# Block placement for the on-chip transpose shared between two engines, with the scan pass's schedule moved one step later

A Trainium2 kernel in raw Bass, reviewed for correctness before it was run.

## The reference

~~~python
import numpy as np
import jax
import jax.numpy as jnp
def _softmax(x, axis=-1):
    return jax.nn.softmax(x, axis=axis)
def _gelu(x):
    return jax.nn.gelu(x, approximate=True)
def _silu(x):
    return jax.nn.silu(x)
def _sigmoid(x):
    return jax.nn.sigmoid(x)
def _layernorm(x, axis=-1, eps=1e-05):
    m = jnp.mean(x, axis=axis, keepdims=True)
    v = jnp.var(x, axis=axis, keepdims=True)
    return (x - m) / jnp.sqrt(v + eps)
def _scatter_add(tgt, idx, src, axis=0):
    return tgt.at[idx].add(src)
def _segment_sum(src, seg, n):
    return jax.ops.segment_sum(src, seg, n)
kernel_name = 'mk_macaron_d1_jaxref_r4_948a5a'
def setup_inputs(seed: int=0):
    np.random.seed(seed)
    _w = jnp.asarray
    def _L0_attn_setup():
        import jax, jax.numpy as jnp
        import numpy as np
        B, T, D, K = (4, 512, 512, 4)
        LN_EPS = 1e-05
        def _gated_scan(lam, z):
            b, t, d = z.shape
            k = lam.shape[0]
            a = jnp.broadcast_to(lam.astype(z.dtype), (b, t, d, k))
            zb = jnp.broadcast_to(z[..., None], (b, t, d, k))
            def combine(c1, c2):
                a1, b1 = c1
                a2, b2 = c2
                return (a1 * a2, b2 + a2 * b1)
            _, m = jax.lax.associative_scan(combine, (a, zb), axis=1)
            return m
        key = jax.random.key(seed)
        k_x, k_w = jax.random.split(key, 2)
        x = jax.random.normal(k_x, (B, T, D), dtype=jnp.float32)
        W = jax.random.normal(k_w, (D, D), dtype=jnp.float32) / np.sqrt(D)
        lam0 = jnp.asarray([0.999, 0.99, 0.9, 0.999], dtype=jnp.float32)
        lam_logit = jnp.log(lam0 / (1.0 - lam0))
        eta = jnp.asarray([1.0, 1.0, 1.0, 0.1], dtype=jnp.float32)
        gamma = jnp.ones((D,), dtype=jnp.float32)
        beta = jnp.zeros((D,), dtype=jnp.float32)
        return {'x': x, 'W': W, 'lam_logit': lam_logit, 'eta': eta, 'gamma': gamma, 'beta': beta}
    _L0_attn_in = _L0_attn_setup()
    def _L0_ffn_setup():
        import jax, jax.numpy as jnp
        import numpy as np
        DIM_IN = 512
        DIM_HIDDEN = 2048
        key = jax.random.key(seed)
        k_x, k_g, k_u, k_d = jax.random.split(key, 4)
        s_in = 1.0 / np.sqrt(DIM_IN)
        s_hid = 1.0 / np.sqrt(DIM_HIDDEN)
        x = jax.random.normal(k_x, (4, 512, DIM_IN), dtype=jnp.float32)
        w_gate = jax.random.uniform(k_g, (DIM_HIDDEN, DIM_IN), jnp.float32, -s_in, s_in)
        w_up = jax.random.uniform(k_u, (DIM_HIDDEN, DIM_IN), jnp.float32, -s_in, s_in)
        w_down = jax.random.uniform(k_d, (DIM_IN, DIM_HIDDEN), jnp.float32, -s_hid, s_hid)
        return {'x': x, 'w_gate': w_gate, 'w_up': w_up, 'w_down': w_down}
    _L0_ffn_in = _L0_ffn_setup()
    _d = {'L0_attn_x': _L0_attn_in['x'], 'L0_attn_W': _L0_attn_in['W'], 'L0_attn_lam_logit': _L0_attn_in['lam_logit'], 'L0_attn_eta': _L0_attn_in['eta'], 'L0_attn_gamma': _L0_attn_in['gamma'], 'L0_attn_beta': _L0_attn_in['beta'], 'L0_ffn_w_gate': _L0_ffn_in['w_gate'], 'L0_ffn_w_up': _L0_ffn_in['w_up'], 'L0_ffn_w_down': _L0_ffn_in['w_down']}
    _x0 = _d['L0_attn_x']
    _d['L0_attn_x'] = jax.random.normal(jax.random.fold_in(jax.random.key(seed), 1), (4, 512, 512), dtype=_x0.dtype)
    del _x0
    return _d
def reference(L0_attn_x, L0_attn_W, L0_attn_lam_logit, L0_attn_eta, L0_attn_gamma, L0_attn_beta, L0_ffn_w_gate, L0_ffn_w_up, L0_ffn_w_down):
    def _L0_attn_ref(x, W, lam_logit, eta, gamma, beta):
        import jax, jax.numpy as jnp
        import numpy as np
        B, T, D, K = (4, 512, 512, 4)
        LN_EPS = 1e-05
        def _gated_scan(lam, z):
            b, t, d = z.shape
            k = lam.shape[0]
            a = jnp.broadcast_to(lam.astype(z.dtype), (b, t, d, k))
            zb = jnp.broadcast_to(z[..., None], (b, t, d, k))
            def combine(c1, c2):
                a1, b1 = c1
                a2, b2 = c2
                return (a1 * a2, b2 + a2 * b1)
            _, m = jax.lax.associative_scan(combine, (a, zb), axis=1)
            return m
        lam = jax.nn.sigmoid(lam_logit)
        z = jnp.einsum('btd,ed->bte', x, W)
        m = _gated_scan(lam, z)
        h = z + jnp.einsum('btdk,k->btd', m, eta)
        mu = jnp.mean(h, axis=-1, keepdims=True)
        var = jnp.mean(jnp.square(h - mu), axis=-1, keepdims=True)
        return gamma * (h - mu) * jax.lax.rsqrt(var + LN_EPS) + beta
    def _L0_ffn_ref(x, w_gate, w_up, w_down):
        import jax, jax.numpy as jnp
        import numpy as np
        DIM_IN = 512
        DIM_HIDDEN = 2048
        gate = jnp.einsum('bsd,hd->bsh', x, w_gate)
        up = jnp.einsum('bsd,hd->bsh', x, w_up)
        gated = jax.nn.silu(gate) * up
        return jnp.einsum('bsh,dh->bsd', gated, w_down)
    x = L0_attn_x
    x = x + 0.5 * _L0_ffn_ref(_layernorm(x, axis=-1), L0_ffn_w_gate, L0_ffn_w_up, L0_ffn_w_down)
    x = x + _L0_attn_ref(_layernorm(x, axis=-1), L0_attn_W, L0_attn_lam_logit, L0_attn_eta, L0_attn_gamma, L0_attn_beta)
    x = x + 0.5 * _L0_ffn_ref(_layernorm(x, axis=-1), L0_ffn_w_gate, L0_ffn_w_up, L0_ffn_w_down)
    return x
_drawn_inputs = setup_inputs
def setup_inputs(seed=0):
    import zlib
    import numpy as np
    out = dict(_drawn_inputs(seed))
    spreads = {'L0_attn_gamma': (1.0, 0.2), 'L0_attn_beta': (0.0, 0.1)}
    factors = {}
    for name, (base, spread) in spreads.items():
        noise = np.random.default_rng([zlib.crc32(name.encode()), seed]).standard_normal(out[name].shape)
        drawn = base * np.exp(spread * noise) if base else spread * noise
        out[name] = jnp.asarray(drawn.astype(out[name].dtype))
    for name, factor in factors.items():
        out[name] = (out[name] * factor).astype(out[name].dtype)
    return out
~~~

## The kernel before

This version passed the check below.

~~~python
from collections import namedtuple
from contextlib import ExitStack
import concourse.bass as bass
from concourse import mybir
F32 = mybir.dt.float32
F32R = mybir.dt.float32r
ALU = mybir.AluOpType
ACT = mybir.ActivationFunctionType
P = 128
EPS = 1e-5
Step = namedtuple("Step", "p odd t tp beside s sp tile f0 f done last")
def macaron_kernel(nc, x_in, w_ffn_in, w_scan_in, lam_logit_in, eta_in, gamma_in, beta_in, out):
    tiles, tokens, D = x_in.shape
    H = w_ffn_in.shape[0] * P
    K = lam_logit_in.shape[0]
    DT = D // P
    ST = tokens // P
    HT = H // P
    GU = 2 * DT * P
    LAST = HT - 1
    passes = 2 * tiles
    LN, PRE, SCAN, POST = 2, 1, 5, 10
    WARM = 24
    SQ = 32
    assert tokens == 512 and D == 512 and DT == ST == 4 and HT == 16 and tiles == 4 and K == 4
    with ExitStack() as ctx:
        def sb(name, shape, dt=F32):
            return ctx.enter_context(nc.sbuf_tensor(name, shape, dt))
        def sem(name):
            return ctx.enter_context(nc.semaphore(name))
        w_ffn = sb("w_ffn", [P, HT, GU + D])
        w_scan = sb("w_scan", [P, DT * P])
        w_scan_hi = sb("w_scan_hi", [P, DT * P], F32R)
        w_scan_lo = sb("w_scan_lo", [P, DT * P], F32R)
        gu_hi = sb("gu_hi", [P, 2, GU], F32R)
        gu_lo = sb("gu_lo", [P, 2, GU], F32R)
        dn_hi = sb("dn_hi", [P, 2, D], F32R)
        dn_lo = sb("dn_lo", [P, 2, D], F32R)
        xt_hi = sb("xt_hi", [P, 2, DT, tokens], F32R)
        xt_lo = sb("xt_lo", [P, 2, DT, tokens], F32R)
        hid = sb("hid", [P, 2, tokens])
        hid_hi = sb("hid_hi", [P, 2, tokens], F32R)
        hid_lo = sb("hid_lo", [P, 2, tokens], F32R)
        x_tok = sb("x_tok", [P, tiles * ST, D])
        rows = sb("rows", [P, 2, D])
        row_t = sb("row_t", [P, DT, P])
        scan_sum = sb("scan_sum", [P, DT, tokens])
        gamma = sb("gamma", [P, D])
        beta = sb("beta", [P, D])
        ident = sb("ident", [P, P])
        lam = sb("lam", [P, K])
        lam_tmp = sb("lam_tmp", [P, 2, K])
        eta = sb("eta", [P, K])
        minus_half = sb("minus_half", [P, ST])
        ln_stats = sb("ln_stats", [P, ST, 6])
        ln_mv = sb("ln_mv", [P, ST, 2])
        ln_ve = sb("ln_ve", [P, ST])
        ln_rstd = sb("ln_rstd", [P, ST])
        post_stats = sb("post_stats", [P, 6])
        post_mv = sb("post_mv", [P, 2])
        post_ve = sb("post_ve", [P, 1])
        post_rstd = sb("post_rstd", [P, 1])
        def bank(name):
            return ctx.enter_context(nc.psum_tensor(name, [P, 512], F32))
        gate_ps = bank("gate_ps")
        up_ps = bank("up_ps")
        down_ps = [bank(f"down_ps{q}") for q in range(ST)]
        aux_ps = [bank(f"aux_ps{q}") for q in range(2)]
        def by_tile(ps):
            return ps[:, :].rearrange("p (c n) -> p c n", c=DT)
        w_arrived = [sem(f"w_arrived{t}") for t in range(HT)]
        gate0_arrived = sem("gate0_arrived")
        gate0_hi_ready = sem("gate0_hi_ready")
        gate0_lo_ready = sem("gate0_lo_ready")
        last_down_done = sem("last_down_done")
        x0_arrived = [sem(f"x0_arrived{s}") for s in range(ST)]
        x_arrived = [sem(f"x_arrived{b}") for b in range(tiles)]
        lam_arrived = sem("lam_arrived")
        rows_arrived = sem("rows_arrived")
        w_scan_arrived = sem("w_scan_arrived")
        stored = sem("stored")
        ident_zero = sem("ident_zero")
        ident_ready = sem("ident_ready")
        exp_done = sem("exp_done")
        lam_steps = sem("lam_steps")
        gu_hi_ready = sem("gu_hi_ready")
        gu_lo_ready = sem("gu_lo_ready")
        dn_hi_ready = sem("dn_hi_ready")
        dn_lo_ready = sem("dn_lo_ready")
        gate_done = sem("gate_done")
        up_done = sem("up_done")
        down_done = sem("down_done")
        silu_done = sem("silu_done")
        hid_done = sem("hid_done")
        hid_hi_ready = sem("hid_hi_ready")
        hid_lo_ready = sem("hid_lo_ready")
        y_added = sem("y_added")
        ln_mv_done = sem("ln_mv_done")
        ln_ve_done = sem("ln_ve_done")
        ln_rstd_done = sem("ln_rstd_done")
        row_ready = sem("row_ready")
        turned = sem("turned")
        xt_hi_ready = sem("xt_hi_ready")
        xt_lo_ready = sem("xt_lo_ready")
        w_scan_hi_ready = sem("w_scan_hi_ready")
        w_scan_lo_ready = sem("w_scan_lo_ready")
        z_done = sem("z_done")
        z_bank_free = sem("z_bank_free")
        scan_steps = sem("scan_steps")
        scan_sum_ready = sem("scan_sum_ready")
        turned_back = sem("turned_back")
        post_mv_done = sem("post_mv_done")
        post_ve_done = sem("post_ve_done")
        post_rstd_done = sem("post_rstd_done")
        post_steps = sem("post_steps")
        def wait(eng, semaphore, n):
            if isinstance(n, int) and n <= 0:
                return
            eng.wait_ge(semaphore, n)
        def ln_count(f):
            return f - ST + 3
        def walk(eng, step, unroll_first=False, unroll_pre=False):
            def run(t, count, beside, p, odd, tile, f, done, last=False, unroll=False):
                def pair(t, s, tp, n):
                    for u in range(n):
                        step(Step(p, odd, t + u, (tp + u) % 2, beside, s + u, u % 2, tile, f,
                                  f + s + u, done, last))
                if count <= 2 or unroll:
                    for s in range(0, count, 2):
                        pair(t + s, s, t % 2, min(2, count - s))
                else:
                    with eng.Fori(0, count // 2) as k:
                        pair(2 * k + t, 2 * k, t % 2, 2)
            def one_pass(p, odd, kind, tile, f, done, final=False):
                plain = dict(p=p, odd=odd, tile=tile, f=f, done=done)
                first = dict(plain, unroll=unroll_first and isinstance(p, int) and p == 0)
                if kind == "scan":
                    run(0, PRE, "", **first)
                    run(PRE, ST, "pre", unroll=unroll_pre, **plain)
                    run(SCAN, DT, "scan", **plain)
                    run(SCAN + DT, POST - SCAN - DT, "", **plain)
                    for s in range(ST + 1):
                        step(Step(p, odd, POST + s, (POST + s) % 2, "post", s, s % 2, tile, f + ST,
                                  f + ST + s, done, False))
                    run(LAST, 1, "", last=final, **plain)
                else:
                    run(0, LN, "", **first)
                    if kind == "ln":
                        run(LN, ST, "ln", **first)
                        run(LN + ST, LAST - 1 - LN - ST, "", **first)
                    else:
                        run(LN, LAST - 1 - LN, "", **first)
                    run(LAST - 1, 1, "", **plain)
                    run(LAST, 1, "", last=final, **plain)
            one_pass(0, 0, "ln", 1, ST, None)
            one_pass(1, 1, "scan", 0, 2 * ST, 0)
            with eng.Fori(1, tiles - 1) as i:
                one_pass(2 * i, 0, "ln", i + 1, 12 * i + 4, i)
                one_pass(2 * i + 1, 1, "scan", i, 12 * i + 8, i - 1)
            one_pass(passes - 2, 0, "scan", tiles - 1, 12 * (tiles - 1) + 4, tiles - 1)
            one_pass(passes - 1, 1, "", None, 12 * tiles, tiles - 2, final=True)
        block = ctx.enter_context(nc.Block())
        @block.sync
        def _(sp):
            x_v = x_in.rearrange("b (s p) d -> b p s d", p=P)
            out_v = out.rearrange("b (s p) d -> b p s d", p=P)
            def load_w(t):
                sp.dma_start(w_ffn[:, t, :], w_ffn_in[t]).then_inc(w_arrived[t], 16)
            def load_x(b):
                sp.dma_start(x_tok[:, b * ST:(b + 1) * ST, :], x_v[b]).then_inc(x_arrived[b], 16)
            def load_w_scan(tile, j):
                wait(sp, w_scan_lo_ready, tile * DT + j)
                sp.dma_start(w_scan[:, :], w_scan_in[j]).then_inc(w_scan_arrived, 16)
            def store(b, p):
                sp.wait_ge(y_added, (p + 1) * ST)
                sp.dma_start(out_v[b], x_tok[:, bass.ds(b * ST, ST), :]).then_inc(stored, 16)
            for s in range(ST):
                sp.dma_start(x_tok[:, s, :], x_v[0, :, s, :]).then_inc(x0_arrived[s], 16)
            sp.dma_start(w_ffn[:, 0, 0:DT * P], w_ffn_in[0, :, 0:DT * P]).then_inc(gate0_arrived, 16)
            sp.dma_start(w_ffn[:, 0, DT * P:GU + D], w_ffn_in[0, :, DT * P:GU + D]).then_inc(w_arrived[0], 16)
            load_w(1)
            load_w(2)
            load_x(1)
            for t in range(3, HT):
                load_w(t)
            for row, row_in, n in ((eta, eta_in, K), (gamma, gamma_in, D), (beta, beta_in, D)):
                sp.dma_start(row[:, :], row_in.rearrange("(o d) -> o d", o=1).to_broadcast([P, n])
                             ).then_inc(rows_arrived, 16)
            for b in range(2, tiles):
                load_x(b)
            for j in range(DT):
                load_w_scan(0, j)
            with sp.Fori(1, tiles - 1) as i:
                store(i - 1, 2 * i)
                with sp.Fori(0, DT) as j:
                    load_w_scan(i, j)
            for j in range(DT):
                load_w_scan(tiles - 1, j)
            store(tiles - 2, passes - 2)
            for q in range(ST):
                sp.wait_ge(y_added, (passes - 1) * ST + q + 1)
                sp.dma_start(out_v[tiles - 1, :, q, :], x_tok[:, (tiles - 1) * ST + q, :]).then_inc(stored, 16)
            sp.wait_ge(stored, 16 * (tiles - 1 + ST))
        @block.scalar
        def _(act):
            def split_gu(p, t, slot, g):
                if isinstance(p, int) and p == 0:
                    act.wait_ge(w_arrived[t], 16)
                wait(act, up_done, g - 1)
                act.copy(gu_hi[:, slot, :], w_ffn[:, t, 0:GU]).then_inc(gu_hi_ready, 1)
            def split_xt(f, slot, s, xt):
                act.wait_ge(turned, f + 1)
                act.copy(xt_hi[:, slot, :, bass.ds(s * P, P)], xt).then_inc(xt_hi_ready, 1)
            def step(c):
                g = c.p * HT + c.t
                if not c.last:
                    last = isinstance(c.t, int) and c.t == LAST
                    if last:
                        split_gu(c.p + 1, 0, (c.tp + 1) % 2, g + 1)
                    else:
                        split_gu(c.p, c.t + 1, (c.tp + 1) % 2, g + 1)
                wait(act, down_done, g - 1)
                act.copy(dn_hi[:, c.tp, :], w_ffn[:, c.t, GU:GU + D]).then_inc(dn_hi_ready, 1)
                act.wait_ge(gate_done, g + 1)
                wait(act, hid_lo_ready, g - 1)
                act.activation(hid[:, c.tp, :], gate_ps[:, :], ACT.Silu).then_inc(silu_done, 1)
                if c.beside == "scan":
                    act.wait_ge(w_scan_arrived, (c.tile * DT + c.s) * 16 + 16)
                    act.copy(w_scan_hi[:, :], w_scan[:, :]).then_inc(w_scan_hi_ready, 1)
                act.wait_ge(hid_done, g + 1)
                wait(act, down_done, g - 1)
                act.copy(hid_hi[:, c.tp, :], hid[:, c.tp, :]).then_inc(hid_hi_ready, 1)
                if c.beside in ("ln", "pre"):
                    split_xt(c.f, 1 - c.odd, c.s, row_t[:, :, :])
                if c.beside == "post" and c.s > 0:
                    split_xt(c.f - 1, 1 - c.odd, c.s - 1, row_t[:, :, :])
            act.dma_start(lam_tmp[:, 0, :], lam_logit_in.rearrange("(o k) -> o k", o=1).to_broadcast([P, K])
                          ).then_inc(lam_arrived, 16)
            act.wait_ge(lam_arrived, 16)
            act.activation(lam_tmp[:, 1, :], lam_tmp[:, 0, :], ACT.Exp, scale=-1.0).then_inc(exp_done, 1)
            act.wait_ge(gate0_arrived, 16)
            act.copy(gu_hi[:, 0, 0:DT * P], w_ffn[:, 0, 0:DT * P]).then_inc(gate0_hi_ready, 1)
            for s in range(ST):
                split_xt(s, 0, s, by_tile(down_ps[s]))
            act.wait_ge(w_arrived[0], 16)
            act.copy(gu_hi[:, 0, DT * P:GU], w_ffn[:, 0, DT * P:GU]).then_inc(gu_hi_ready, 1)
            walk(act, step, unroll_first=True)
        @block.gpsimd
        def _(pool):
            def ln(f, u):
                pool.wait_ge(ln_ve_done, ln_count(f))
                pool.tensor_tensor(ln_rstd[:, u:u + 1], ln_ve[:, u:u + 1], minus_half[:, 0:1], ALU.pow
                                   ).then_inc(ln_rstd_done, 1)
            def post_norm(n):
                pool.wait_ge(post_ve_done, n + 1)
                pool.tensor_tensor(post_rstd[:, :], post_ve[:, :], minus_half[:, 0:1], ALU.pow
                                   ).then_inc(post_rstd_done, 1)
            def split_gu(t, slot, g):
                pool.wait_ge(gu_hi_ready, g + 1)
                pool.tensor_tensor(gu_lo[:, slot, :], w_ffn[:, t, 0:GU], gu_hi[:, slot, :].bitcast(F32),
                                   ALU.subtract).then_inc(gu_lo_ready, 1)
            def step(c):
                g = c.p * HT + c.t
                if c.beside in ("ln", "pre"):
                    ln(c.f, c.sp)
                if c.beside == "post" and c.s < ST:
                    post_norm(c.tile * ST + c.s)
                if not c.last:
                    last = isinstance(c.t, int) and c.t == LAST
                    split_gu(0 if last else c.t + 1, (c.tp + 1) % 2, g + 1)
                pool.wait_ge(dn_hi_ready, g + 1)
                pool.tensor_tensor(dn_lo[:, c.tp, :], w_ffn[:, c.t, GU:GU + D], dn_hi[:, c.tp, :].bitcast(F32),
                                   ALU.subtract).then_inc(dn_lo_ready, 1)
                if c.beside == "post" and c.s < ST:
                    ln(c.f, c.sp)
                if c.beside == "scan":
                    pool.wait_ge(w_scan_hi_ready, c.tile * DT + c.s + 1)
                    pool.tensor_tensor(w_scan_lo[:, :], w_scan[:, :], w_scan_hi[:, :].bitcast(F32),
                                       ALU.subtract).then_inc(w_scan_lo_ready, 1)
            pool.memset(ident[:, :], 0.0).then_inc(ident_zero, 1)
            pool.memset(minus_half[:, :], -0.5).then_inc(ident_zero, 1)
            pool.wait_ge(ident_zero, 2)
            pool.affine_select(out=ident[:, :], in_=ident[:, :], compare_op=ALU.not_equal, fill=1.0, base=0,
                               pattern=[[-1, P]], channel_multiplier=1).then_inc(ident_ready, 1)
            for u in range(0, ST, 2):
                pool.wait_ge(ln_ve_done, u // 2 + 1)
                pool.tensor_tensor(ln_rstd[:, u:u + 2], ln_ve[:, u:u + 2], minus_half[:, u:u + 2], ALU.pow
                                   ).then_inc(ln_rstd_done, 1)
            pool.wait_ge(gate0_hi_ready, 1)
            pool.tensor_tensor(gu_lo[:, 0, 0:DT * P], w_ffn[:, 0, 0:DT * P], gu_hi[:, 0, 0:DT * P].bitcast(F32),
                               ALU.subtract).then_inc(gate0_lo_ready, 1)
            pool.wait_ge(gu_hi_ready, 1)
            pool.tensor_tensor(gu_lo[:, 0, DT * P:GU], w_ffn[:, 0, DT * P:GU],
                               gu_hi[:, 0, DT * P:GU].bitcast(F32), ALU.subtract).then_inc(gu_lo_ready, 1)
            walk(pool, step)
        @block.vector
        def _(dve):
            def stats(f, u, x):
                dve.bn_stats(ln_stats[:, u, :], x)
                dve.drain()
                dve.bn_aggr(ln_mv[:, u, :], ln_stats[:, u, :]).then_inc(ln_mv_done, 1)
                dve.wait_ge(ln_mv_done, f + 1)
                dve.tensor_scalar(ln_ve[:, u:u + 1], ln_mv[:, u, 1:2], EPS, None, ALU.add).then_inc(ln_ve_done, 1)
            def norm(f, u, x, row):
                dve.wait_ge(ln_rstd_done, ln_count(f))
                dve.tensor_scalar(row, x, ln_mv[:, u, 0:1], ln_rstd[:, u:u + 1], ALU.subtract,
                                  ALU.mult).then_inc(row_ready, 1)
            def turn_blocks(f):
                dve.wait_ge(row_ready, f + 1)
                dve.transpose(rows[:, 1, :], rows[:, 0, :])
                dve.drain()
            def place_blocks(f):
                blocks = rows[:, 1, :].rearrange("p (c n) -> p c n", c=DT)
                dve.wait_ge(xt_hi_ready, f)
                for tok in range(0, P, SQ):
                    for feat in range(0, P, SQ):
                        last = dve.tensor_copy(row_t[feat:feat + SQ, :, tok:tok + SQ],
                                               blocks[tok:tok + SQ, :, feat:feat + SQ])
                last.then_inc(turned, 1)
            def split_xt(f, slot, s, xt):
                dve.wait_ge(xt_hi_ready, f + 1)
                dst = bass.ds(s * P, P)
                dve.tensor_tensor(xt_lo[:, slot, :, dst], xt,
                                  xt_hi[:, slot, :, dst].bitcast(F32), ALU.subtract).then_inc(xt_lo_ready, 1)
            def scan(c):
                n = c.tile * DT + c.s
                z = aux_ps[c.sp][:, :]
                total = scan_sum[:, c.s, :]
                def m(k):
                    return dve.tensor_tensor_scan(rows[:, k % 2, :], lam[:, k:k + 1].to_broadcast([P, tokens]),
                                                  z, 0.0, ALU.mult, ALU.add)
                def add(k, to):
                    return dve.scalar_tensor_tensor(total, rows[:, k % 2, :], eta[:, k:k + 1], to, ALU.mult,
                                                    ALU.add)
                dve.wait_ge(rows_arrived, 48)
                dve.drain()
                dve.wait_ge(z_done, n + 1)
                m(0).then_inc(scan_steps, 1)
                m(1).then_inc(scan_steps, 1)
                dve.wait_ge(scan_steps, n * 6 + 1)
                add(0, z).then_inc(scan_steps, 1)
                dve.wait_ge(scan_steps, n * 6 + 3)
                m(2).then_inc(scan_steps, 1)
                add(1, total).then_inc(scan_steps, 1)
                dve.wait_ge(scan_steps, n * 6 + 5)
                m(3).then_inc(z_bank_free, 1)
                add(2, total).then_inc(scan_steps, 1)
                dve.wait_ge(z_bank_free, n + 3)
                dve.wait_ge(scan_steps, n * 6 + 6)
                add(3, total).then_inc(scan_sum_ready, 1)
            def post(c):
                n = c.tile * ST + c.s
                if c.s < ST:
                    x = x_tok[:, c.tile * ST + c.s, :]
                    dve.wait_ge(turned_back, n + 1)
                    dve.bn_stats(post_stats[:, :], aux_ps[c.sp][:, :])
                    dve.drain()
                    dve.bn_aggr(post_mv[:, :], post_stats[:, :]).then_inc(post_mv_done, 1)
                    dve.wait_ge(post_mv_done, n + 1)
                    dve.tensor_scalar(post_ve[:, :], post_mv[:, 1:2], EPS, None, ALU.add).then_inc(post_ve_done, 1)
                if c.s > 0:
                    norm(c.f - 1, 1 - c.sp, x_tok[:, c.tile * ST + c.s - 1, :], rows[:, 0, :])
                    turn_blocks(c.f - 1)
                if c.s < ST:
                    dve.scalar_tensor_tensor(rows[:, 0, :], aux_ps[c.sp][:, :], post_mv[:, 0:1], gamma[:, :],
                                             ALU.subtract, ALU.mult).then_inc(post_steps, 1)
                if c.s > 0:
                    place_blocks(c.f - 1)
                if c.s < ST:
                    dve.wait_ge(post_steps, n * 3 + 1)
                    dve.wait_ge(post_rstd_done, n + 1)
                    dve.scalar_tensor_tensor(rows[:, 0, :], rows[:, 0, :], post_rstd[:, 0:1], beta[:, :],
                                             ALU.mult, ALU.add).then_inc(post_steps, 1)
                    dve.wait_ge(post_steps, n * 3 + 2)
                    dve.tensor_tensor(x, x, rows[:, 0, :], ALU.add).then_inc(post_steps, 1)
                    dve.drain()
                    stats(c.f, c.sp, x)
            def add_y(p, b):
                dve.wait_ge(down_done, (p + 1) * HT)
                for q in range(ST):
                    x = x_tok[:, b * ST + q, :]
                    dve.scalar_tensor_tensor(x, down_ps[q][:, :], 0.5, x, ALU.mult, ALU.add).then_inc(y_added, 1)
            def step(c):
                g = c.p * HT + c.t
                if c.beside == "ln":
                    for b in (1,) if isinstance(c.p, int) and c.p == 0 else range(2, tiles):
                        dve.wait_ge(x_arrived[b], 16)
                if c.beside == "post":
                    post(c)
                if c.beside == "pre":
                    dve.drain()
                if c.beside in ("ln", "pre"):
                    x = x_tok[:, c.tile * ST + c.s, :]
                    stats(c.f, c.sp, x)
                    norm(c.f, c.sp, x, rows[:, 0, :])
                    turn_blocks(c.f)
                    place_blocks(c.f)
                dve.wait_ge(silu_done, g + 1)
                dve.wait_ge(up_done, g + 1)
                dve.tensor_tensor(hid[:, c.tp, :], hid[:, c.tp, :], up_ps[:, :], ALU.mult).then_inc(hid_done, 1)
                dve.wait_ge(hid_hi_ready, g + 1)
                wait(dve, down_done, g - 1)
                dve.tensor_tensor(hid_lo[:, c.tp, :], hid[:, c.tp, :], hid_hi[:, c.tp, :].bitcast(F32),
                                  ALU.subtract).then_inc(hid_lo_ready, 1)
                if isinstance(c.t, int) and c.t == 0 and c.done is not None:
                    add_y(c.p - 1, c.done)
                if c.beside in ("ln", "pre"):
                    split_xt(c.f, 1 - c.odd, c.s, row_t[:, :, :])
                if c.beside == "post" and c.s > 0:
                    split_xt(c.f - 1, 1 - c.odd, c.s - 1, row_t[:, :, :])
                if c.beside == "scan":
                    scan(c)
            dve.memset(post_mv[:, :], 0.0).then_inc(z_bank_free, 1)
            dve.memset(post_ve[:, :], 0.0).then_inc(z_bank_free, 1)
            def first_stats(u):
                for s in (u, u + 1):
                    dve.wait_ge(x0_arrived[s], 16)
                    dve.bn_stats(ln_stats[:, s, :], x_tok[:, s, :])
                dve.drain()
                for s in (u, u + 1):
                    dve.bn_aggr(ln_mv[:, s, :], ln_stats[:, s, :]).then_inc(ln_mv_done, 1)
                dve.wait_ge(ln_mv_done, u + 2)
                dve.tensor_scalar(ln_ve[:, u:u + 2], ln_mv[:, u:u + 2, 1], EPS, None, ALU.add
                                  ).then_inc(ln_ve_done, 1)
            def first_norm(u):
                dve.wait_ge(ln_rstd_done, u // 2 + 1)
                for s in (u, u + 1):
                    dve.tensor_scalar(scan_sum[:, s, :], x_tok[:, s, :], ln_mv[:, s, 0:1], ln_rstd[:, s:s + 1],
                                      ALU.subtract, ALU.mult).then_inc(row_ready, 1)
            for u in range(0, ST, 2):
                first_stats(u)
            for u in range(0, ST, 2):
                first_norm(u)
            for s in range(ST):
                split_xt(s, 0, s, by_tile(down_ps[s]))
            dve.wait_ge(exp_done, 1)
            dve.tensor_scalar(lam_tmp[:, 0, :], lam_tmp[:, 1, :], 1.0, None, ALU.add).then_inc(lam_steps, 1)
            dve.wait_ge(lam_steps, 1)
            dve.reciprocal(lam[:, :], lam_tmp[:, 0, :]).then_inc(lam_steps, 1)
            dve.wait_ge(lam_steps, 2)
            walk(dve, step)
            for q in range(ST):
                x = x_tok[:, (tiles - 1) * ST + q, :]
                dve.wait_ge(last_down_done, q + 1)
                dve.scalar_tensor_tensor(x, down_ps[q][:, :], 0.5, x, ALU.mult, ALU.add).then_inc(y_added, 1)
        @block.tensor
        def _(pe):
            def three(dst, a_hi, a_lo, b_hi, b_lo, start, stop):
                pe.matmul(dst, a_hi, b_hi, start=start, stop=False)
                pe.matmul(dst, a_hi, b_lo, start=False, stop=False)
                return pe.matmul(dst, a_lo, b_hi, start=False, stop=stop)
            def turn(f, row, ps):
                pe.wait_ge(row_ready, f + 1)
                for c in range(DT):
                    last = pe.transpose(ps[:, c * P:(c + 1) * P], row[:, c * P:(c + 1) * P], ident[:, :])
                last.then_inc(turned, 1)
            def down(slot, g, start, stop, final=False):
                pe.wait_ge(hid_lo_ready, g + 1)
                pe.wait_ge(dn_lo_ready, g + 1)
                for q in range(ST):
                    a = slice(q * P, (q + 1) * P)
                    last = three(down_ps[q][:, :], hid_hi[:, slot, a], hid_lo[:, slot, a], dn_hi[:, slot, :],
                                 dn_lo[:, slot, :], start, stop)
                    if final:
                        last.then_inc(last_down_done, 1)
                if not final:
                    last.then_inc(down_done, 1)
            def step(c):
                g = c.p * HT + c.t
                at = c.t if isinstance(c.t, int) else None
                if c.beside == "post" and c.s < ST:
                    pe.wait_ge(scan_sum_ready, (c.tile + 1) * DT)
                    wait(pe, post_steps, (c.tile * ST + c.s - 1) * 3)
                    for e in range(DT):
                        last = pe.transpose(aux_ps[c.sp][:, e * P:(e + 1) * P],
                                            scan_sum[:, e, c.s * P:(c.s + 1) * P], ident[:, :])
                    last.then_inc(turned_back, 1)
                if at == 0:
                    pe.wait_ge(xt_hi_ready, c.f0)
                for base, dst, free, done in ((0, gate_ps, silu_done, gate_done),
                                              (DT * P, up_ps, hid_done, up_done)):
                    if at == 0 and isinstance(c.p, int) and c.p == 0 and dst is gate_ps:
                        pe.wait_ge(gate0_lo_ready, 1)
                    else:
                        pe.wait_ge(gu_lo_ready, g + 1)
                    wait(pe, free, g)
                    w = [slice(base + k * P, base + (k + 1) * P) for k in range(DT)]
                    if at == 0 and dst is gate_ps:
                        for k in range(DT):
                            pe.matmul(dst[:, :], gu_hi[:, c.tp, w[k]], xt_hi[:, c.odd, k, :], start=k == 0,
                                      stop=False)
                            pe.matmul(dst[:, :], gu_lo[:, c.tp, w[k]], xt_hi[:, c.odd, k, :], start=False,
                                      stop=False)
                        pe.wait_ge(xt_lo_ready, c.f0)
                        for k in range(DT):
                            last = pe.matmul(dst[:, :], gu_hi[:, c.tp, w[k]], xt_lo[:, c.odd, k, :],
                                             start=False, stop=k == DT - 1)
                    else:
                        for k in range(DT):
                            last = three(dst[:, :], gu_hi[:, c.tp, w[k]], gu_lo[:, c.tp, w[k]],
                                         xt_hi[:, c.odd, k, :], xt_lo[:, c.odd, k, :], k == 0, k == DT - 1)
                    last.then_inc(done, 1)
                if at == 0:
                    if c.done is not None:
                        down((c.tp + 1) % 2, g - 1, False, True)
                else:
                    if at == 1:
                        wait(pe, y_added, c.p * ST)
                    down((c.tp + 1) % 2, g - 1, at == 1, False)
                if c.beside == "scan":
                    unit = c.tile * DT + c.s
                    if c.sp == 0:
                        pe.wait_ge(xt_lo_ready, c.f0 + ST)
                    pe.wait_ge(w_scan_lo_ready, unit + 1)
                    pe.wait_ge(z_bank_free, unit + 1)
                    for k in range(DT):
                        a = slice(k * P, (k + 1) * P)
                        last = three(aux_ps[c.sp][:, :], w_scan_hi[:, a], w_scan_lo[:, a],
                                     xt_hi[:, 1 - c.odd, k, :], xt_lo[:, 1 - c.odd, k, :], k == 0, k == DT - 1)
                    last.then_inc(z_done, 1)
            pe.wait_ge(ident_ready, 1)
            for _ in range(WARM):
                pe.matmul(gate_ps[:, 0:P], ident[:, :], ident[:, :], start=True, stop=True)
            for f in range(ST):
                turn(f, scan_sum[:, f, :], down_ps[f])
            walk(pe, step, unroll_pre=True)
            down(LAST % 2, passes * HT - 1, False, True, final=True)
def kernel(**inputs):
    import numpy as np
    import concourse.bacc as bacc
    from concourse.bass_utils import run_bass_kernel_spmd
    def tiles_of(w):
        r, f = w.shape
        return w.reshape(r // P, P, f // P, P).transpose(0, 3, 2, 1)
    x = np.ascontiguousarray(inputs["L0_attn_x"])
    gate = tiles_of(np.asarray(inputs["L0_ffn_w_gate"]))
    up = tiles_of(np.asarray(inputs["L0_ffn_w_up"]))
    down = np.asarray(inputs["L0_ffn_w_down"])
    n = gate.shape[0]
    w_ffn = np.concatenate([gate.reshape(n, P, -1), up.reshape(n, P, -1), down.T.reshape(n, P, -1)], axis=2)
    w_scan = tiles_of(np.asarray(inputs["L0_attn_W"]))
    arrays = {
        "x_in": x,
        "w_ffn_in": np.ascontiguousarray(w_ffn),
        "w_scan_in": np.ascontiguousarray(w_scan.reshape(w_scan.shape[0], P, -1)),
        "lam_logit_in": np.ascontiguousarray(inputs["L0_attn_lam_logit"]),
        "eta_in": np.ascontiguousarray(inputs["L0_attn_eta"]),
        "gamma_in": np.ascontiguousarray(inputs["L0_attn_gamma"]),
        "beta_in": np.ascontiguousarray(inputs["L0_attn_beta"]),
    }
    nc = bacc.Bacc("TRN2", target_bir_lowering=False, num_devices=1, dynamic_dma_scratch_size=1024)
    args = [nc.dram_tensor(name, a.shape, F32, kind="ExternalInput").ap() for name, a in arrays.items()]
    out = nc.dram_tensor("out", x.shape, F32, kind="ExternalOutput").ap()
    macaron_kernel(nc, *args, out)
    r = run_bass_kernel_spmd(nc, [arrays], core_ids=[0])
    return r.results[0]["out"]
~~~

## The change

The version takes load off the Vector engine. After the 32×32 block transpose, the sixteen block copies that finish the 128×128 turn are split: Vector places the blocks of the first 64 tokens and Scalar places the other 64. Two new semaphores, `blocks_turned` and `blocks_placed`, hand the blocks over and collect both halves before the high/low split of `xt`. The scan pass starts its `pre`, `scan` and `post` phases one step later, so the last post step becomes step `LAST` and the Tensor engine no longer needs an unrolled `pre` phase.

~~~diff
--- before.py
+++ after.py
@@ -18,9 +18,9 @@
     HT = H // P
     GU = 2 * DT * P
     LAST = HT - 1
     passes = 2 * tiles
-    LN, PRE, SCAN, POST = 2, 1, 5, 10
+    PRE, SCAN, POST = 2, 6, 11
     WARM = 24
     SQ = 32
     assert tokens == 512 and D == 512 and DT == ST == 4 and HT == 16 and tiles == 4 and K == 4
     with ExitStack() as ctx:
@@ -67,8 +67,20 @@
         down_ps = [bank(f"down_ps{q}") for q in range(ST)]
         aux_ps = [bank(f"aux_ps{q}") for q in range(2)]
         def by_tile(ps):
             return ps[:, :].rearrange("p (c n) -> p c n", c=DT)
+        def place_blocks(copy, tokens_at):
+            blocks = rows[:, 1, :].rearrange("p (c n) -> p c n", c=DT)
+            for tok in tokens_at:
+                for feat in range(0, P, SQ):
+                    last = copy(row_t[feat:feat + SQ, :, tok:tok + SQ], blocks[tok:tok + SQ, :, feat:feat + SQ])
+            last.then_inc(blocks_placed, 1)
+        def turns(c):
+            if c.beside in ("ln", "pre"):
+                return c.f, c.s
+            if c.beside == "post" and c.s > 0:
+                return c.f - 1, c.s - 1
+            return None
         w_arrived = [sem(f"w_arrived{t}") for t in range(HT)]
         gate0_arrived = sem("gate0_arrived")
         gate0_hi_ready = sem("gate0_hi_ready")
         gate0_lo_ready = sem("gate0_lo_ready")
@@ -98,8 +110,10 @@
         ln_mv_done = sem("ln_mv_done")
         ln_ve_done = sem("ln_ve_done")
         ln_rstd_done = sem("ln_rstd_done")
         row_ready = sem("row_ready")
+        blocks_turned = sem("blocks_turned")
+        blocks_placed = sem("blocks_placed")
         turned = sem("turned")
         xt_hi_ready = sem("xt_hi_ready")
         xt_lo_ready = sem("xt_lo_ready")
         w_scan_hi_ready = sem("w_scan_hi_ready")
@@ -118,9 +132,9 @@
                 return
             eng.wait_ge(semaphore, n)
         def ln_count(f):
             return f - ST + 3
-        def walk(eng, step, unroll_first=False, unroll_pre=False):
+        def walk(eng, step, unroll_first=False):
             def run(t, count, beside, p, odd, tile, f, done, last=False, unroll=False):
                 def pair(t, s, tp, n):
                     for u in range(n):
                         step(Step(p, odd, t + u, (tp + u) % 2, beside, s + u, u % 2, tile, f,
@@ -135,22 +149,21 @@
                 plain = dict(p=p, odd=odd, tile=tile, f=f, done=done)
                 first = dict(plain, unroll=unroll_first and isinstance(p, int) and p == 0)
                 if kind == "scan":
                     run(0, PRE, "", **first)
-                    run(PRE, ST, "pre", unroll=unroll_pre, **plain)
+                    run(PRE, ST, "pre", **plain)
                     run(SCAN, DT, "scan", **plain)
                     run(SCAN + DT, POST - SCAN - DT, "", **plain)
                     for s in range(ST + 1):
                         step(Step(p, odd, POST + s, (POST + s) % 2, "post", s, s % 2, tile, f + ST,
                                   f + ST + s, done, False))
-                    run(LAST, 1, "", last=final, **plain)
                 else:
-                    run(0, LN, "", **first)
+                    run(0, PRE, "", **first)
                     if kind == "ln":
-                        run(LN, ST, "ln", **first)
-                        run(LN + ST, LAST - 1 - LN - ST, "", **first)
+                        run(PRE, ST, "ln", **first)
+                        run(PRE + ST, LAST - 1 - PRE - ST, "", **first)
                     else:
-                        run(LN, LAST - 1 - LN, "", **first)
+                        run(PRE, LAST - 1 - PRE, "", **first)
                     run(LAST - 1, 1, "", **plain)
                     run(LAST, 1, "", last=final, **plain)
             one_pass(0, 0, "ln", 1, ST, None)
             one_pass(1, 1, "scan", 0, 2 * ST, 0)
@@ -207,11 +220,14 @@
                 if isinstance(p, int) and p == 0:
                     act.wait_ge(w_arrived[t], 16)
                 wait(act, up_done, g - 1)
                 act.copy(gu_hi[:, slot, :], w_ffn[:, t, 0:GU]).then_inc(gu_hi_ready, 1)
-            def split_xt(f, slot, s, xt):
-                act.wait_ge(turned, f + 1)
-                act.copy(xt_hi[:, slot, :, bass.ds(s * P, P)], xt).then_inc(xt_hi_ready, 1)
+            def split_first_xt(s):
+                act.wait_ge(turned, s + 1)
+                act.copy(xt_hi[:, 0, :, s * P:(s + 1) * P], by_tile(down_ps[s])).then_inc(xt_hi_ready, 1)
+            def split_xt(f, s, slot):
+                act.wait_ge(blocks_placed, 2 * (f - ST) + 2)
+                act.copy(xt_hi[:, slot, :, bass.ds(s * P, P)], row_t[:, :, :]).then_inc(xt_hi_ready, 1)
             def step(c):
                 g = c.p * HT + c.t
                 if not c.last:
                     last = isinstance(c.t, int) and c.t == LAST
@@ -220,8 +236,11 @@
                     else:
                         split_gu(c.p, c.t + 1, (c.tp + 1) % 2, g + 1)
                 wait(act, down_done, g - 1)
                 act.copy(dn_hi[:, c.tp, :], w_ffn[:, c.t, GU:GU + D]).then_inc(dn_hi_ready, 1)
+                if turns(c):
+                    act.wait_ge(blocks_turned, turns(c)[0] - ST + 1)
+                    place_blocks(act.copy, range(P // 2, P, SQ))
                 act.wait_ge(gate_done, g + 1)
                 wait(act, hid_lo_ready, g - 1)
                 act.activation(hid[:, c.tp, :], gate_ps[:, :], ACT.Silu).then_inc(silu_done, 1)
                 if c.beside == "scan":
@@ -229,20 +248,18 @@
                     act.copy(w_scan_hi[:, :], w_scan[:, :]).then_inc(w_scan_hi_ready, 1)
                 act.wait_ge(hid_done, g + 1)
                 wait(act, down_done, g - 1)
                 act.copy(hid_hi[:, c.tp, :], hid[:, c.tp, :]).then_inc(hid_hi_ready, 1)
-                if c.beside in ("ln", "pre"):
-                    split_xt(c.f, 1 - c.odd, c.s, row_t[:, :, :])
-                if c.beside == "post" and c.s > 0:
-                    split_xt(c.f - 1, 1 - c.odd, c.s - 1, row_t[:, :, :])
+                if turns(c):
+                    split_xt(*turns(c), 1 - c.odd)
             act.dma_start(lam_tmp[:, 0, :], lam_logit_in.rearrange("(o k) -> o k", o=1).to_broadcast([P, K])
                           ).then_inc(lam_arrived, 16)
             act.wait_ge(lam_arrived, 16)
             act.activation(lam_tmp[:, 1, :], lam_tmp[:, 0, :], ACT.Exp, scale=-1.0).then_inc(exp_done, 1)
             act.wait_ge(gate0_arrived, 16)
             act.copy(gu_hi[:, 0, 0:DT * P], w_ffn[:, 0, 0:DT * P]).then_inc(gate0_hi_ready, 1)
             for s in range(ST):
-                split_xt(s, 0, s, by_tile(down_ps[s]))
+                split_first_xt(s)
             act.wait_ge(w_arrived[0], 16)
             act.copy(gu_hi[:, 0, DT * P:GU], w_ffn[:, 0, DT * P:GU]).then_inc(gu_hi_ready, 1)
             walk(act, step, unroll_first=True)
         @block.gpsimd
@@ -306,22 +323,20 @@
                 dve.tensor_scalar(row, x, ln_mv[:, u, 0:1], ln_rstd[:, u:u + 1], ALU.subtract,
                                   ALU.mult).then_inc(row_ready, 1)
             def turn_blocks(f):
                 dve.wait_ge(row_ready, f + 1)
-                dve.transpose(rows[:, 1, :], rows[:, 0, :])
+                dve.wait_ge(xt_hi_ready, f)
+                dve.transpose(rows[:, 1, :], rows[:, 0, :]).then_inc(blocks_turned, 1)
                 dve.drain()
-            def place_blocks(f):
-                blocks = rows[:, 1, :].rearrange("p (c n) -> p c n", c=DT)
-                dve.wait_ge(xt_hi_ready, f)
-                for tok in range(0, P, SQ):
-                    for feat in range(0, P, SQ):
-                        last = dve.tensor_copy(row_t[feat:feat + SQ, :, tok:tok + SQ],
-                                               blocks[tok:tok + SQ, :, feat:feat + SQ])
-                last.then_inc(turned, 1)
-            def split_xt(f, slot, s, xt):
+            def split_first_xt(s):
+                dve.wait_ge(xt_hi_ready, s + 1)
+                dst = slice(s * P, (s + 1) * P)
+                dve.tensor_tensor(xt_lo[:, 0, :, dst], by_tile(down_ps[s]),
+                                  xt_hi[:, 0, :, dst].bitcast(F32), ALU.subtract).then_inc(xt_lo_ready, 1)
+            def split_xt(f, s, slot):
                 dve.wait_ge(xt_hi_ready, f + 1)
                 dst = bass.ds(s * P, P)
-                dve.tensor_tensor(xt_lo[:, slot, :, dst], xt,
+                dve.tensor_tensor(xt_lo[:, slot, :, dst], row_t[:, :, :],
                                   xt_hi[:, slot, :, dst].bitcast(F32), ALU.subtract).then_inc(xt_lo_ready, 1)
             def scan(c):
                 n = c.tile * DT + c.s
                 z = aux_ps[c.sp][:, :]
@@ -364,9 +379,9 @@
                 if c.s < ST:
                     dve.scalar_tensor_tensor(rows[:, 0, :], aux_ps[c.sp][:, :], post_mv[:, 0:1], gamma[:, :],
                                              ALU.subtract, ALU.mult).then_inc(post_steps, 1)
                 if c.s > 0:
-                    place_blocks(c.f - 1)
+                    place_blocks(dve.tensor_copy, range(0, P // 2, SQ))
                 if c.s < ST:
                     dve.wait_ge(post_steps, n * 3 + 1)
                     dve.wait_ge(post_rstd_done, n + 1)
                     dve.scalar_tensor_tensor(rows[:, 0, :], rows[:, 0, :], post_rstd[:, 0:1], beta[:, :],
@@ -393,9 +408,9 @@
                     x = x_tok[:, c.tile * ST + c.s, :]
                     stats(c.f, c.sp, x)
                     norm(c.f, c.sp, x, rows[:, 0, :])
                     turn_blocks(c.f)
-                    place_blocks(c.f)
+                    place_blocks(dve.tensor_copy, range(0, P // 2, SQ))
                 dve.wait_ge(silu_done, g + 1)
                 dve.wait_ge(up_done, g + 1)
                 dve.tensor_tensor(hid[:, c.tp, :], hid[:, c.tp, :], up_ps[:, :], ALU.mult).then_inc(hid_done, 1)
                 dve.wait_ge(hid_hi_ready, g + 1)
@@ -403,12 +418,10 @@
                 dve.tensor_tensor(hid_lo[:, c.tp, :], hid[:, c.tp, :], hid_hi[:, c.tp, :].bitcast(F32),
                                   ALU.subtract).then_inc(hid_lo_ready, 1)
                 if isinstance(c.t, int) and c.t == 0 and c.done is not None:
                     add_y(c.p - 1, c.done)
-                if c.beside in ("ln", "pre"):
-                    split_xt(c.f, 1 - c.odd, c.s, row_t[:, :, :])
-                if c.beside == "post" and c.s > 0:
-                    split_xt(c.f - 1, 1 - c.odd, c.s - 1, row_t[:, :, :])
+                if turns(c):
+                    split_xt(*turns(c), 1 - c.odd)
                 if c.beside == "scan":
                     scan(c)
             dve.memset(post_mv[:, :], 0.0).then_inc(z_bank_free, 1)
             dve.memset(post_ve[:, :], 0.0).then_inc(z_bank_free, 1)
@@ -431,9 +444,9 @@
                 first_stats(u)
             for u in range(0, ST, 2):
                 first_norm(u)
             for s in range(ST):
-                split_xt(s, 0, s, by_tile(down_ps[s]))
+                split_first_xt(s)
             dve.wait_ge(exp_done, 1)
             dve.tensor_scalar(lam_tmp[:, 0, :], lam_tmp[:, 1, :], 1.0, None, ALU.add).then_inc(lam_steps, 1)
             dve.wait_ge(lam_steps, 1)
             dve.reciprocal(lam[:, :], lam_tmp[:, 0, :]).then_inc(lam_steps, 1)
@@ -522,9 +535,9 @@
             for _ in range(WARM):
                 pe.matmul(gate_ps[:, 0:P], ident[:, :], ident[:, :], start=True, stop=True)
             for f in range(ST):
                 turn(f, scan_sum[:, f, :], down_ps[f])
-            walk(pe, step, unroll_pre=True)
+            walk(pe, step)
             down(LAST % 2, passes * HT - 1, False, True, final=True)
 def kernel(**inputs):
     import numpy as np
     import concourse.bacc as bacc
~~~

## The check

The check is the build for the chip, then a run in the instruction-level simulator with its race detector on. The run must end, and the outputs must be finite and agree with the reference within bounds. The ways it can end:

A. it passes
B. a data race: two accesses to the same memory (SBUF, PSUM or DRAM) that nothing orders, a PSUM bank conflict among them
C. a semaphore race: a wait that different increments can meet, or an increment or clear that is not ordered with a wait and can change what the wait sees
D. deadlock or hang: instructions wait on each other for ever, whether the build finds the cycle, the simulator stops, or the run times out
E. NaN or inf turns up in an output or on the way
F. wrong values: finite, but they differ from the reference by more than the check allows
G. a read of memory that was never written or still holds another tile's data, or an access out of bounds
H. the build refuses the kernel: no space, an operand or instruction that the hardware rules do not allow, or a check of the builder such as low-precision accumulation
I. the chip stops the program with an error

## The review, before the run

**`rows[:, 1, :]`.** Vector's transpose writes it, and both engines now read it. Scalar reads after `act.wait_ge(blocks_turned, turns(c)[0] - ST + 1)`. The first turn is f=4, so the wait is 1, and f rises without gaps to 47 (wait 44), with one increment per turn.
- The next transpose waits `xt_hi_ready >= f`. After start-up, Scalar raises that only in `split_xt`, after `blocks_placed` has counted its own copies, so the overwrite is ordered.
- `m(1)` of the scan also writes this row. It comes after Vector's `split_xt` of `pre` s=3, which waits `xt_hi_ready, f + 1`. Safe.

**`row_t`.** Vector writes token columns 0:64 and Scalar writes 64:128. The strided ranges interleave, but the bytes are disjoint. The earlier version already had such unordered neighbours at start-up, where Scalar wrote one `xt_hi` token slice while Vector read another.
- Scalar's read waits `2 * (f - ST) + 2`, which needs both halves. Vector's read follows `xt_hi_ready`.
- Write after read, Vector: its `xt_hi_ready` wait now sits in `turn_blocks`, still ahead of its copies.
- Write after read, Scalar: its write for f+1 must follow Vector's `xt_lo` read for f. That read precedes the f+1 transpose in Vector's queue, usually with a `drain` between.
- For post s=4 there is no drain. Order rests on FIFO completion and the `row_ready` wait. The earlier version already relied on in-order completion when only the last of 16 copies raised `turned`.

**`blocks_placed`.** Two engines increment it without mutual order, but the only wait is for the full total. Vector cannot add its next increment before that wait is met, because its next turn needs Scalar's `xt_hi_ready`. No other set of increments reaches the value. `rows_arrived` at 48 has the same form.

**Deadlock.** Scalar now blocks on `blocks_turned` before its Silu. Up to that turn, besides the `x_arrived` loads in `ln` steps and its waits on its own work, Vector's step needs:
- GpSimd's `ln_rstd`;
- in post, `turned_back` from the start of the Tensor step;
- the previous step's `xt_hi_ready`.

None needs Scalar's later work in the same step. Scalar issues `gu_hi` and `dn_hi` before blocking, so GpSimd can proceed. In post, `norm` uses the `ln` from GpSimd's previous step.

**Step arithmetic.**
- Scan pass: 0–1 plain, 2–5 `pre`, 6–9 `scan`, 10 plain, 11–15 `post`. That is sixteen steps, so dropping `run(LAST, ...)` is right, and `final` only reaches pass 7.
- `t` is a Python int in steps 0, 1 and 15, so the `at == 0`, `at == 1` and `c.t == LAST` tests still fire. Scalar and GpSimd both prepare the next pass's tile 0.
- Slot parity holds: loops start at even t, and post uses `(POST + s) % 2`.

**Pass boundary.** The last `xt` piece is now made at the end of step 15. The next pass waits `xt_hi_ready, c.f0` and then `xt_lo_ready, c.f0`, with f0 = 16, 28, 40 and 48 matching the totals. Step 15's Scalar and Vector work needs only Tensor's step 15, so there is no cycle.

**`xt` slot reuse.** The scan reads slot `1 - odd` in steps 6–9. Post writes it from step 12, after `gate_done` on Scalar and `up_done` on Vector. `pre` overwrites a slot last read in the previous pass. Safe.

**`aux_ps`, `scan_sum`, `w_scan`.** All waits are unchanged and the gap before post is still one step.

**Numerics and shapes.** The block mapping is unchanged and all 16 blocks are covered. The high and low splits read the same fp32 `row_t`.

**Build.** Scalar copies now read partitions `tok` and write partitions `feat`, both 32-aligned with 32 partitions in dim 0. Vector did the same before. The `.then_inc` on Vector's `transpose` and the products in the wait expressions look ordinary.

The place that deserves least trust is Scalar's write of `row_t` against Vector's `xt_lo` read at post s=4, which has no `drain` and relies on in-order completion together with the `row_ready` and `blocks_turned` waits. Next are the cross-quadrant copies on Scalar.

A 87%, B 5%, C 2%, D 2%, E 0.5%, F 1%, G 0.5%, H 1.5%, I 0.5%.

Forecast: A

## The result

The version passed the check.

## Why

The pass shows that the build accepted the code, the run ended, the race detector stayed silent and the values were within bounds. The reasons below come from the code. No run with a part left out is shown.

**`blocks_turned`.** The first four transposes run on the Tensor engine and do not touch this semaphore. The fifth, f=4, is the first to raise it, so Scalar's `act.wait_ge(blocks_turned, turns(c)[0] - ST + 1)` asks for 1 there and for 44 at f=47. Without `- ST` it would ask for 5 at f=4. Scalar would stop before its Silu, and Vector would stop later in the same step at `dve.wait_ge(silu_done, g + 1)`, with the count stuck at 1. Not run.

**`blocks_placed`.** Each engine adds one per turn, and `act.wait_ge(blocks_placed, 2 * (f - ST) + 2)` needs both. The total is unambiguous because neither engine can run ahead:
- Scalar's next increment comes after this wait in its own queue.
- Vector's next increment comes after its `split_xt` wait, `dve.wait_ge(xt_hi_ready, f + 1)`, and that count is raised by the Scalar copy behind the wait.

By count, a wait for one less would need only one engine's half. The order of Vector's 64 tokens before Scalar's read would then rest on `act.wait_ge(hid_done, g + 1)`, whose increment Vector makes after its copies in its queue. Not run.

**`rows[:, 1, :]`.** Scalar reads it now, so the next transpose must not overwrite it early. Scalar raises `xt_hi_ready` for row f only after its own block copies are counted. Vector has waited for that value in `split_xt` before it reaches the next turn. The wait moved into `turn_blocks` asks for the same value again, so for this buffer it is a second guard.

**`row_t`.** The two halves are disjoint in the token index, 0–63 and 64–127 of each of the four column tiles. The full read follows the `blocks_placed` wait on Scalar and the `xt_hi_ready` wait on Vector. Scalar's next writes must also follow Vector's `xt_lo` read. That read precedes `norm` and the next transpose in Vector's queue, and only the transpose lets Scalar go on. At the last post step no `drain` stands between, so order rests on Vector finishing in queue order plus the `row_ready` wait. The earlier version, which passed, relied on the same rule: one increment on the last of sixteen copies stood for all.

**Steps.** `PRE, SCAN, POST = 2, 6, 11` gives 2 + 4 + 4 + 1 + 5 = 16 steps. The fifth post step is step 15, so the removed `run(LAST, 1, "", last=final, **plain)` has been replaced, not lost. Keeping it would have run step 15 twice while `g` stayed the same.

With `PRE` at 2, steps 0 and 1 are always plain Python integers. Tensor's `at == 1` test, which waits on `y_added` and restarts the down accumulation, therefore fires without `unroll_pre`. With the old `PRE` of 1 and no unrolling, step 1 would have become a loop expression and the test would have been false. Not run.

**Not settled.** Nothing shown says whether the split made the kernel faster. A silent detector does not show by which rule it accepted the order at the last post step.

## On a chip

The simulator pass leaves open whether Vector's `xt_lo` read of `row_t` has really ended on a chip before Scalar's next block copies, and whether an increment on the last of eight copies covers the other seven. The Trainium skill, page "VectorE: DVE Perf Modes", warns that the pipeline drain between Vector instructions does not by itself make same-engine data visible. That is a neighbouring case, and nothing shown measures this one.

## The review in hindsight

The forecast was right. The deciding step was the `blocks_placed` argument: two engines raise one semaphore, and the review showed that Vector cannot add its next increment until the full-total wait is met. For Scalar, which the review did not spell out, its own queue order gives the same. The step count to sixteen closed the other large risk.

The doubt over `row_t` at post s=4 was fairly placed. It was answered by pointing at an order the passing earlier version already used.

Two places could have been sharper. The review credits the wait moved into `turn_blocks` for protecting `rows[:, 1, :]` and Vector's writes, but Vector's previous `split_xt` already waits for the same `xt_hi_ready` value, so the move carries no new order.

The review also says the `at == 1` test still fires, but does not link this to the removal of `unroll_pre`. That removal rests on `PRE` having become 2.

## What to carry to other kernels

When one engine's work is split between two that raise the same semaphore, check that the wait asks for the full total and that neither engine can add its next increment before that wait is met. A buffer that gains a second reader needs its next write traced back to that reader's last use.

When a schedule shifts, recount the steps of the pass, and check that every step tested by its number is still a plain integer and not a loop expression.
